# A change to a kernel

A Trainium2 kernel in raw Bass. Each change is traced through the code before it is run; then its result is given, and at the end why.

## The inputs

From the reference program:

~~~python
kernel_name = 'mk_hybrid_d1_jaxref_r8_01a65c'
~~~

The reference program's inputs, by name, type and shape:

~~~text
L0_attn_a_x: float32 [2, 2048, 128]
L0_attn_b_qkv_w: float32 [128, 384]
L0_attn_b_c1: float32 []
L0_attn_b_c2: float32 []
L0_attn_b_conv1_w: float32 [4, 1, 3]
L0_attn_b_gn_g: float32 [4]
L0_attn_b_gn_b: float32 [4]
L0_attn_b_conv2_w: float32 [1, 4, 3]
L0_attn_b_conv2_b: float32 [1]
L0_attn_b_ch_w1: float32 [128, 32]
L0_attn_b_ch_b1: float32 [32]
L0_attn_b_ch_w2: float32 [32, 128]
L0_attn_b_ch_b2: float32 [128]
L0_attn_b_proj_w: float32 [128, 128]
L0_attn_b_proj_b: float32 [128]
L0_ffn_wqkv: float32 [2, 128, 1536]
L0_ffn_q_scale: float32 [2, 64]
L0_ffn_k_scale: float32 [2, 64]
L0_ffn_wo: float32 [2, 512, 128]
L0_ffn_ln_g: float32 [2, 128]
L0_ffn_ln_b: float32 [2, 128]
L0_ffn_w1: float32 [2, 128, 682]
L0_ffn_b1: float32 [2, 682]
L0_ffn_w2: float32 [2, 341, 128]
L0_ffn_b2: float32 [2, 128]
~~~

## The kernel

This version passes the check below. Parts that the changes do not touch are left out, as marked.

~~~python
from contextlib import ExitStack
import numpy as np
import concourse.bass as bass
from concourse import mybir
F32 = mybir.dt.float32
BF16 = mybir.dt.bfloat16
F32R = mybir.dt.float32r
ALU = mybir.AluOpType
ACT = mybir.ActivationFunctionType
AX = mybir.AxisListType
NB, N, D = 2, 2048, 128
NT = N // 128
NH, DH, W = 8, 64, 64
HID = 341
CW = [114, 114, 113]
C0 = [0, 114, 228]
CH = 512
NCH = NB * N // CH
EPS = 1e-5
NF = 3
NEG = -1e30
class Op:
    def __init__(self, eng, fn, waits):
        self.eng, self.fn, self.waits, self.mark, self.table = eng, fn, waits, None, False
class Load:
    def __init__(self, sem, value):
        self.sem, self.value = sem, value
class Queues:
    def __init__(self):
        self.q = {e: [] for e in ("sync", "tensor", "vector", "scalar", "gpsimd")}
        self.dma_sems = 0
# ... lines 32 to 45 left out
    def last(self):
        return [[o for o in q if not o.table][-1:] for e, q in self.q.items() if e != "sync"]
    def emit(self, block, sems):
# ... lines 49 to 59 left out
        def run(eng, name):
            seen = {}
            for o in self.q[name]:
                for w in o.waits:
                    key, value = (w.eng, w.mark) if isinstance(w, Op) else (id(w.sem), w.value)
                    if seen.get(key, 0) >= value:
                        continue
                    seen[key] = value
                    eng.wait_ge(sems[w.eng] if isinstance(w, Op) else w.sem, value)
                ins = o.fn(eng)
                if o.mark is not None:
                    ins.then_inc(sems[name], 1)
# ... lines 72 to 77 left out
    def __init__(self, n, start=None):
        self.n, self.i, self.held = n, 0, [start] * n
    def take(self):
        k = self.i % self.n
        self.i += 1
        return k, self.held[k]
    def free(self, k, *ops):
        self.held[k] = list(ops)
def build(nc, a, out):
    ctx = ExitStack()
    with ctx:
        def sb(name, shape, dt=F32):
            return ctx.enter_context(nc.sbuf_tensor(name, shape, dt))
        def sem(name):
            return ctx.enter_context(nc.semaphore(name))
        sems = {e: sem("c_" + e) for e in ("sync", "tensor", "vector", "scalar", "gpsimd")}
        Q = Queues()
        def T(fn, *w):
            return Q.op("tensor", fn, *w)
        def V(fn, *w):
            return Q.op("vector", fn, *w)
        def A(fn, *w):
            return Q.op("scalar", fn, *w)
        def G(fn, *w):
            return Q.op("gpsimd", fn, *w)
        def tables():
            A(lambda e: e.preload_act_table_set("natural_log_exp_and_others")).table = True
        n_loads = [0]
        def load(pairs, *w):
            s = sem(f"d{n_loads[0]}")
            n_loads[0] += 1
            for dst, src in pairs:
                Q.op("sync", lambda e, dst=dst, src=src: e.dma_start(dst, src).then_inc(s, 16), *w)
                w = ()
            return Load(s, 16 * len(pairs))
        yT = sb("yT", [128, NB, N])
        HH = sb("HH", [128, NB, N + 4], F32R)
        HL = sb("HL", [128, NB, N + 4], F32R)
        TB = sb("TB", [128, 2, 2, NT, 2, DH])
        wqh = sb("wqh", [128, 3 * NH * DH], F32R)
        wql = sb("wql", [128, 3 * NH * DH], F32R)
        wo = sb("wo", [128, 4, D])
        w1 = sb("w1", [128, 2 * HID])
        w2 = sb("w2", [114, 3, D])
        wb = sb("wb", [128, 3 * D])
        wp = sb("wp", [128, D])
        cw1 = sb("cw1", [128, 32])
        cw2 = sb("cw2", [32, D])
        cst = sb("cst", [128, 7, 128])
        cenr = sb("cenr", [128, 128], F32R)
        mk = sb("mk", [128, 3, 384], BF16)
        idb = sb("idb", [128, 128], BF16)
        sel = sb("sel", [8, 8, 128], BF16)
        qks = sb("qks", [128, 2, 2, DH])
        b1c = sb("b1c", [114, 2, 6])
        b1r = sb("b1r", [114, 6])
        vec = sb("vec", [128, 64])
        cstv = sb("cstv", [128, 4])
        ident, cen, avg, sdn, sup, edn, eup = (cst[:, i, :] for i in range(7))
        PS = ctx.enter_context(nc.psum_tensor("PS", [128, 8, 512], F32))
        xsave = nc.dram_tensor("xsave", (128, NB * N), F32, kind="Internal").ap()
        scopes = []
        names = [0]
        def arena(n, shape, dt=F32, parts=128):
            names[0] += 1
            t = scopes[-1].enter_context(nc.sbuf_tensor(f"t{names[0]}", [parts] + list(shape), dt))
            return t[tuple(slice(None) for _ in range(len(shape) + 1))]
        def phase(f):
            def g(*args):
                scopes.append(ExitStack())
                with scopes[-1]:
                    r = f(*args)
                scopes.pop()
                return r
            return g
        def halves(out, a, b, w, more=(), last=True):
            (ah, al), (bh, bl) = a, b
            T(lambda e: e.matmul(out, ah, bh, start=not more, stop=False, skip_group_check=True), w)
            T(lambda e: e.matmul(out, ah, bl, start=False, stop=False, skip_group_check=True))
            return T(lambda e: e.matmul(out, al, bh, start=False, stop=last, skip_group_check=True))
        def split(hi, lo, src, e_hi, e_lo, *w):
            o = e_hi(lambda e: (e.copy if e_hi is A else e.tensor_copy)(hi, src), *w)
            return [o, e_lo(lambda e: e.tensor_tensor(lo, src, hi.bitcast(F32) if hi.dtype == F32R else hi,
                                                      ALU.subtract), o, *w)]
        xs = [ExitStack(), None]
        def take_x():
            names[0] += 1
            xs[1] = xs[0].enter_context(nc.sbuf_tensor(f"x{names[0]}", [128, NB, N], F32))
        take_x()
        scopes.append(ExitStack())
        xtok = arena(0, [NB * NT, D])
        mkf = arena(0, [1152])
        self32 = arena(0, [1024], F32, 8)
        xd = a["L0_attn_a_x"].rearrange("b (t p) d -> p (b t) d", p=128)
        ld_cst = load([(cst[:, :, :], a["c_f32"])])
        ld_x = [load([(xtok[:, 8 * i:8 * i + 8, :], xd[:, 8 * i:8 * i + 8, :])]) for i in range(4)]
        ld_mk = load([(mkf, a["c_mask"]), (self32, a["c_sel"])])
        bc = lambda ap, n: ap.rearrange("(o n) -> o n", o=1).to_broadcast([128, n])
        ld_tb = load([(TB[:, 1, :, :, :, :].rearrange("p a b c d -> p (a b c d)"), a["c_rope"]),
                      (qks[:, :, 0, :], a["L0_ffn_q_scale"].rearrange("(o l) d -> o l d", o=1).to_broadcast([128, 2, DH])),
                      (qks[:, :, 1, :], a["L0_ffn_k_scale"].rearrange("(o l) d -> o l d", o=1).to_broadcast([128, 2, DH]))])
        col = lambda ap: ap.rearrange("(p o) -> p o", o=1)
        small = []
        for l in range(2):
            small += [(vec[:, l:l + 1], col(a["L0_ffn_ln_g"][l])), (vec[:, 2 + l:3 + l], col(a["L0_ffn_ln_b"][l])),
                      (vec[:, 4 + l:5 + l], col(a["L0_ffn_b2"][l]))]
            for g in range(2):
                for i in range(3):
                    s0 = HID * g + C0[i]
                    small.append((b1c[0:CW[i], l, 3 * g + i:3 * g + i + 1], col(a["L0_ffn_b1"][l, s0:s0 + CW[i]])))
        small += [(vec[:, 6:7], col(a["L0_attn_b_proj_b"])), (vec[:, 7:8], col(a["L0_attn_b_ch_b2"])),
# ... lines 189 to 195 left out
                  (cw1[:, :], a["L0_attn_b_ch_w1"]), (cw2[:, :], a["L0_attn_b_ch_w2"])]
        ld_small = load(small)
        wait_attn_w = [None]
        wait_ffn_w = [None]
        def load_attn_w(l, stage, *w):
            ld = load([(stage, a["L0_ffn_wqkv"][l]),
                       (wo[:, :, :], a["L0_ffn_wo"][l].rearrange("(c p) d -> p c d", p=128))], *w)
            wait_attn_w[0] = [ld] + split(wqh[:, :], wql[:, :], stage, V, G, ld, *w)
        def load_ffn_w(l, *w):
            wait_ffn_w[0] = load([(w1[:, :], a["L0_ffn_w1"][l])] +
                                 [(w2[0:CW[i], i, :], a["L0_ffn_w2"][l, C0[i]:C0[i] + CW[i], :]) for i in range(3)], *w)
        load_ffn_w(0)
        tables()
        t0 = V(lambda e: e.tensor_copy(mk[:, :, :].rearrange("p a b -> p (a b)"), mkf), ld_mk)
        t1 = V(lambda e: e.tensor_copy(idb[:, :], ident), ld_cst)
        t2 = V(lambda e: e.tensor_copy(sel[:, :, :].rearrange("p a b -> p (a b)"), self32), ld_mk)
        t3 = V(lambda e: e.memset(cstv[:, 0:1], EPS))
        t4 = V(lambda e: e.memset(cstv[:, 1:2], -64.0))
        t5 = V(lambda e: e.tensor_copy(cenr[:, :], cen), ld_cst)
        k_consts = [t0, t1, t2, t3, t4, t5]
        eps_ap = cstv[:, 0:1]
        def barrier():
            return Q.last()
        ring = Ring(8)
        x_parts = []
        for g in range(8):
            k, held = ring.take()
            for j in range(4):
                mm = T(lambda e, g=g, j=j, k=k: e.transpose(PS[:, k, j * 128:(j + 1) * 128], xtok[:, 4 * g + j, :], ident),
                       ld_cst, ld_x[g // 2], held)
            dst = xs[1][:, g // 4, (g % 4) * 512:(g % 4 + 1) * 512]
            x_parts.append(V(lambda e, k=k, dst=dst: e.tensor_copy(dst, PS[:, k, :]), mm))
        scopes.pop().close()
        def chunk(t, c):
            return t[:, c // 4, (c % 4) * CH:(c % 4 + 1) * CH]
        def layernorm(ready, banks, put, more=lambda: None):
            sq = [arena(CH, [CH]) for _ in range(3)]
            rs = [arena(CH, [CH]) for _ in range(3)]
            free = banks.held[1]
            ps, rsq, rrs = banks, Ring(3, free), Ring(3, free)
            done = []
            held = []
            late = []
            for c in range(NCH + 3):
                if c < NCH:
                    more()
                    kc, h = ps.take()
                    T(lambda e, c=c, kc=kc: e.matmul(PS[:, kc, :], cenr[:, :], chunk(HH, c), start=True, stop=False),
                      ready[c], h, t5)
                    m1 = T(lambda e, c=c, kc=kc: e.matmul(PS[:, kc, :], cenr[:, :], chunk(HL, c), start=False, stop=True))
                    ks, h = rsq.take()
                    s1 = A(lambda e, kc=kc, ks=ks: e.activation(sq[ks], PS[:, kc, :], ACT.Square), m1, h)
                    held.append((c, kc, ks, s1))
                if late:
                    done.append(late.pop()())
                if 2 <= c < NCH + 2:
                    cc, kc, ks, s1 = held[c - 2]
# ... lines 253 to 255 left out
                    kr, h = rrs.take()
                    s2 = A(lambda e, kv=kv, kr=kr: e.activation(rs[kr], PS[:, kv, :], ACT.Ln, bias=eps_ap), m2, h, t3)
                    ps.free(kv, s2)
                    s3 = A(lambda e, kr=kr: e.activation(rs[kr], rs[kr], ACT.Exp, scale=-0.5), s2)
                    v, rest = put(cc, PS[:, kc, :], rs[kr], s3)
                    ps.free(kc, v)
                    rrs.free(kr, v)
                    late.append(rest)
            return done
        @phase
        def self_attention(ready):
            xT = xs[1]
            bar = barrier()
            ntok = arena(0, [NT, 128])
            nf = [arena(0, [128]) for _ in range(3)]
            nh = [arena(0, [128], F32R) for _ in range(3)]
            nl = [arena(0, [128], F32R) for _ in range(3)]
            E = [arena(0, [1024]) for _ in range(2)]
# ... lines 274 to 278 left out
            def sequence(b):
# ... lines 280 to 290 left out
                def scores(m, h):
# ... lines 292 to 297 left out
                    ex[m, h] = A(lambda e: e.activation(
                        E[h], PS[:, 2 * h:2 * h + 2, :].rearrange("p a b -> p (a b)"),
                        ACT.Exp, bias=cstv[:, 1:2], accum_out=zz[:, 2 * (m % 3) + h:2 * (m % 3) + h + 1]),
                        mm, lows.get((m - 1, h)), scl.get(m - 3), t4, bar)
                    hs = slice(h * 1024, (h + 1) * 1024)
                    lows[m, h] = split(Eh[m % 3][:, hs], El[m % 3][:, hs], E[h], A, V, ex[m, h], pv.get(m - 3))
                def normalise(m):
                    q = m % 3
                    s = V(lambda e: e.tensor_tensor(zz[:, 6 + q:7 + q], zz[:, 2 * q:2 * q + 1], zz[:, 2 * q + 1:2 * q + 2],
                                                    ALU.add), ex[m, 0], ex[m, 1], scl.get(m - 3))
                    r = V(lambda e: e.reciprocal(zz[:, 9 + q:10 + q], zz[:, 6 + q:7 + q]), s)
                    f = V(lambda e: e.tensor_scalar(nf[q], ntok[:, m, :], zz[:, 9 + q:10 + q], None, ALU.mult),
                          r, tr[m // 4], pv.get(m - 3), scl.get(m - 3))
                    scl[m] = split(nh[q], nl[q], nf[q], V, V, f)
                def weighted(m, h):
                    for j in (2 * h, 2 * h + 1):
                        js = slice(j * 512, (j + 1) * 512)
                        (ah, al), (bh, bl) = (nh[m % 3], nl[m % 3]), (Eh[m % 3][:, js], El[m % 3][:, js])
                        o = PS[:, 4 + j, :]
                        w = [scl[m], lows[m, j // 2], tr]
                        T(lambda e, o=o, ah=ah, bh=bh: e.matmul(o, ah, bh, start=(m == 0), stop=False), w)
                        T(lambda e, o=o, ah=ah, bl=bl: e.matmul(o, ah, bl, start=False, stop=False))
                        mm = T(lambda e, o=o, al=al, bh=bh: e.matmul(o, al, bh, start=False, stop=(m == NT - 1)))
                    pv[m] = mm
                for m in range(NT + 2):
                    for h in range(2):
                        if m < NT:
                            scores(m, h)
                        if m >= 2:
                            weighted(m - 2, h)
                    if m < NT:
                        normalise(m)
                for j in range(4):
                    dst = xT[:, b, j * 512:(j + 1) * 512]
                    out_ops.append(V(lambda e, j=j, dst=dst: e.tensor_tensor(dst, PS[:, 4 + j, :], dst, ALU.add),
                                     pv[NT - 1]))
            ld_w = load([(stage, a["L0_ffn_wqkv"][0]),
                         (wo[:, :, :], a["L0_ffn_wo"][0].rearrange("(c p) d -> p c d", p=128))], bar)
            sequence(0)
            wait_attn_w[0] = [ld_w] + split(wqh[:, :], wql[:, :], stage, V, G, ld_w, bar)
            sequence(1)
            return out_ops
        def shift(ready, done, n):
            for c in range(len(done), min(NCH, len(done) + n)):
                b, n0 = c // 4, (c % 4) * CH
                w = ready[c:c + 2]
                z = [V(lambda e, t=t, b=b: e.tensor_scalar(t[64:128, b, 0:1], vec[64:128, 0:1], 0.0, None, ALU.mult),
                       w, ld_small) for t in (HH, HL)] if n0 == 0 else None
                o = split(HH[0:64, b, n0:n0 + CH], HL[0:64, b, n0:n0 + CH], yT[0:64, b, n0:n0 + CH], V, V, w)
                o2 = split(HH[64:128, b, n0 + 1:n0 + 1 + CH], HL[64:128, b, n0 + 1:n0 + 1 + CH],
                           yT[64:128, b, n0:n0 + CH], A, V, w)
                done.append([o, o2, z, done[-1][1:] if c % 4 else None])
        def plain(src, ready, free):
            return [split(chunk(HH, c), chunk(HL, c), chunk(src, c), A, V if c % 2 else G, ready[c], free)
                    for c in range(NCH)]
        @phase
        def local_attention(l, ready, saved):
            bar = [barrier(), saved]
            h_ready = []
            shift(ready, h_ready, 2)
            sq = arena(1024, [NH * 2, DH])
            qn = arena(1024, [NH * 2, DH])
            ta = [arena(1024, [NH * 2, DH]) for _ in range(2)]
            tc = arena(1024, [NH * 2, DH])
            ss = arena(64, [2, 32])
            RQ = 8
            qH = arena(0, [4, RQ * 128 + 64], BF16)
            qL = arena(0, [4, RQ * 128 + 64], BF16)
            kH = arena(0, [4, RQ * 128 + 64], BF16)
            kL = [arena(0, [4, 128], BF16) for _ in range(4)]
            va = [arena(1024, [4, 256]) for _ in range(3)]
            PT = [arena(384, [2, 192]) for _ in range(6)]
            ND = [[arena(768, [2, 2, 192]) for _ in range(2)] for _ in range(2)]
            mx = [arena(8, [8]) for _ in range(2)]
            mT = arena((RQ * 128 + 64) // 2, [RQ * 128 + 64], BF16, 8)
            lnd = [arena(256, [2, 128]) for _ in range(2)]
            ot = [arena(512, [4, 128]) for _ in range(2)]
            ones = [V(lambda e, i=i: e.memset(va[i][:, :, 64:192], 1.0), bar) for i in range(3)]
            zk = V(lambda e: e.memset(kH[:, :, 0:64], 0.0), bar)
            ra, rm, rs, rv = Ring(3, bar), Ring(2, bar), Ring(2, bar), Ring(1, bar)
            rqn, rta, rtc, rsq, rss = Ring(1, bar), Ring(2, bar), Ring(1, bar), Ring(1, bar), Ring(2, bar)
            rkL, rva, rPT, rmx, rlnd, rot = (Ring(4, bar), Ring(3, bar), Ring(6, bar), Ring(2, bar), Ring(2, bar),
                                             Ring(2, bar))
            wait_w = wait_attn_w[0]
            R = {}
            tiles = [(b, t) for b in range(NB) for t in range(NT)]
            nt = len(tiles)
            def project(i):
                b, t = tiles[i]
                ops = []
                banks = []
                for x in range(2):
                    k, h = ra.take()
                    ts, xsl = slice(t * 128, (t + 1) * 128), slice(x * 512, (x + 1) * 512)
                    ops.append(halves(PS[:, k, :], (HH[:, b, ts], HL[:, b, ts]), (wqh[:, xsl], wql[:, xsl]),
                                      [h, h_ready[i // 4], wait_w, bar]))
# ... lines 394 to 398 left out
            def norms(i):
                ops, banks, ks, a1 = R["p", i]
                kss, h2 = rss.take()
                v1 = V(lambda e: e.tensor_reduce(ss[:, kss, 0:16], sq, AX.X, ALU.add), a1, h2)
                rsq.free(ks, v1)
                v2 = V(lambda e: e.tensor_scalar(ss[:, kss, 0:16], ss[:, kss, 0:16], 1e-24, None, ALU.max), v1)
                a2 = A(lambda e: e.activation(ss[:, kss, 16:32], ss[:, kss, 0:16], ACT.Ln), v2)
                a3 = A(lambda e: e.activation(ss[:, kss, 16:32], ss[:, kss, 16:32], ACT.Exp, scale=-0.5), a2)
                R["ss", i] = (kss, a3)
            def rope(i):
# ... lines 409 to 412 left out
                v3 = [V(lambda e, x=x: e.tensor_tensor(
                    qn[:, 8 * x:8 * x + 8, :], PS[:, banks[x], :].rearrange("p (a b) -> p a b", b=DH),
                    ss[:, kss, 16 + 8 * x:24 + 8 * x].rearrange("p (a o) -> p a o", o=1).to_broadcast([128, NH, DH]), ALU.mult),
                    a3, h) for x in range(2)]
                ra.free(banks[0], v3[0])
# ... lines 418 to 421 left out
                qv = qn.rearrange("p (x h) d -> p x h d", x=2)
                tab = lambda c: TB[:, l, c, t, :, :].rearrange("p x (o d) -> p x o d", o=1).to_broadcast([128, 2, NH, DH])
                v4 = V(lambda e: e.tensor_tensor(ta[ka].rearrange("p (x h) d -> p x h d", x=2), qv, tab(0), ALU.mult),
                       v3, h, tb_ready)
# ... lines 426 to 434 left out
            def turn(i, x):
# ... lines 436 to 446 left out
                if x == 0:
# ... lines 448 to 455 left out
                    ra.free(k, o)
                else:
                    kk, h = rkL.take()
                    o = split(kH[:, :, 64 + c0:192 + c0], kL[kk], src, A, V, mm, w, h)
                    if i % RQ == RQ - 1:
                        if t < NT - 1:
                            o.append(A(lambda e: e.copy(kH[:, :, 0:64], src[:, :, 64:128]), mm, w, o))
                        else:
                            o.append(V(lambda e: e.memset(kH[:, :, 0:64], 0.0), w, o))
                    R["k", i] = (kk, o)
# ... lines 466 to 468 left out
            def maxima(i, n):
                g, s = divmod(n, 2)
                b, t = tiles[i]
                c0 = (i % RQ) * 128
                k, h = rm.take()
                need = [R["q", i], R["k", i][1], R["k", i - 1][1] if i else zk]
                T(lambda e: e.matmul(PS[:, 3 + k, 0:384], idb[:, :], mk[:, 0 if t else 1, :], start=True, stop=False,
                                     skip_group_check=True), h, k_consts)
                for c in range(2):
                    mm = T(lambda e, c=c: e.matmul(PS[:, 3 + k, 192 * c:192 * c + 192],
                                                   qH[64 * s:64 * s + 64, 2 * g + c, c0:c0 + 128],
                                                   kH[64 * s:64 * s + 64, 2 * g + c, c0:c0 + 192],
                                                   start=False, stop=True, skip_group_check=True), need)
                if n == 0:
                    R["mx", i] = [rmx.take(), []]
                (km, h), lst = R["mx", i]
                v = V(lambda e: e.tensor_reduce(mx[km][:, 4 * g + s:4 * g + s + 3:2],
                                                PS[:, 3 + k, 0:384].rearrange("p (a b) -> p a b", b=192), AX.X, ALU.max,
                                                negate=True), mm, h)
                rm.free(k, v)
                lst.append(v)
                if n == 3:
                    R["Mw", i] = mm
            def turn_maxima(i):
                (km, _), lst = R.pop(("mx", i))
                k, h = ra.take()
                mm = T(lambda e: e.transpose(PS[0:8, k, 0:128], mx[km], ident), lst, h)
                rmx.free(km, mm)
                c0 = (i % RQ) * 128
                w = [bar, R.get(("S", i - RQ)), R.get(("S", i - RQ - 1))]
                o = [A(lambda e: e.copy(mT[:, c0:c0 + 128], PS[0:8, k, 0:128]), mm, w)]
                if i % RQ == 0 and i > 0:
                    o.append(A(lambda e: e.copy(mT[:, RQ * 128:RQ * 128 + 64], PS[0:8, k, 0:64]), mm, w))
                ra.free(k, o)
                R["m", i] = o
            def values(i):
                b, t = tiles[i]
                k, h = ra.take()
                ts = slice(t * 128, (t + 1) * 128)
                mm = halves(PS[:, k, :], (HH[:, b, ts], HL[:, b, ts]), (wqh[:, 1024:1536], wql[:, 1024:1536]),
                            [h, h_ready[i // 4], wait_w, bar])
                kv, h = rva.take()
                src = PS[:, k, :].rearrange("p (a s d) -> p a s d", s=2, d=DH)
                o = [A(lambda e, s=s: e.copy(va[kv][:, :, 192 * s:192 * s + 64], src[:, :, s, :]), mm, h, ones)
                     for s in range(2)]
                ra.free(k, o)
                R["v", i] = (kv, o)
            def scores(i, n):
                g, s = divmod(n, 2)
                b, t = tiles[i]
                nq = 192 if t < NT - 1 else 128
                c0 = (i % RQ) * 128
                kk, okt = R["k", i]
                need = [R["q", i], R["m", i], okt]
                if nq == 192:
                    need += [R["q", i + 1], R["m", i + 1]]
                k, h = rs.take()
                T(lambda e: e.matmul(PS[:, 5 + k, 0:384], idb[:, :], mk[:, 2, :], start=True, stop=False,
                                     skip_group_check=True), h, k_consts)
                for c in range(2):
                    T(lambda e, c=c: e.matmul(PS[:, 5 + k, 192 * c:192 * c + nq], sel[:, 4 * g + 2 * c + s, :],
                                              mT[:, c0:c0 + nq], start=False, stop=False, skip_group_check=True), need)
                rows = slice(64 * s, 64 * s + 64)
                for c in range(2):
                    p = 2 * g + c
                    kh, kl = kH[rows, p, 64 + c0:192 + c0], kL[kk][rows, p, :]
                    qh, ql = qH[rows, p, c0:c0 + nq], qL[rows, p, c0:c0 + nq]
                    for x, y in ((kh, qh), (kh, ql), (kl, qh)):
                        mm = T(lambda e, c=c, x=x, y=y: e.matmul(PS[:, 5 + k, 192 * c:192 * c + nq], x, y, start=False,
                                                                 stop=True, skip_group_check=True), need)
                kp, h = rPT.take()
                src = PS[:, 5 + k, 0:384].rearrange("p (a b) -> p a b", b=192)[:, :, 0:nq]
                ae = A(lambda e: e.activation(PT[kp][:, :, 0:nq], src, ACT.Exp), mm, h)
                rs.free(k, ae)
                R["e", i, n] = (kp, ae)
                if n == 3:
                    rkL.free(kk, mm)
                    R["S", i] = mm
            def gather(i, n):
                g, s = divmod(n, 2)
                b, t = tiles[i]
                nq = 192 if t < NT - 1 else 128
                kv, ov = R["v", i]
                kp, ae = R.pop(("e", i, n))
                k, h = rv.take()
                for c in range(2):
                    mm = T(lambda e, c=c: e.matmul(PS[:, 7 + k, 192 * c:192 * c + nq],
                                                   va[kv][:, 2 * g + c, 128 * s:128 * s + 128],
                                                   PT[kp][:, c, 0:nq],
                                                   start=True, stop=True, skip_group_check=True), h, ae, ov)
                rPT.free(kp, mm)
                if n == 3:
                    rva.free(kv, mm)
                nd, old = ND[g][i % 2], ND[g][(i + 1) % 2]
                w = R.get(("nd", i - 1, g)), R.get(("nd", i - 2, g)), bar
                lo, hi = slice(64 * s, 64 * s + 64), slice(64 - 64 * s, 128 - 64 * s)
                src = PS[:, 7 + k, 0:384].rearrange("p (a b) -> p a b", b=192)[:, :, 0:nq]
                cp = [A(lambda e: e.copy(nd[lo, 0, :, 0:nq], src[lo, :, :]), mm, w),
                      A(lambda e: e.copy(nd[lo, 1, :, 0:nq], src[hi, :, :]), mm, w)]
                rv.free(k, cp)
                R["cp", i, n] = cp
            def finish(i, g):
# ... lines 571 to 573 left out
                if t:
                    cp = [V(lambda e: e.tensor_tensor(nd[:, :, :, 0:64], nd[:, :, :, 0:64], old[:, :, :, 128:192], ALU.add),
                            cp)]
                kl, h = rlnd.take()
                a1 = A(lambda e: e.activation(lnd[kl], nd[:, 1, :, 0:128], ACT.Ln), cp, h)
                a2 = A(lambda e: e.activation(lnd[kl], lnd[kl], ACT.Exp, scale=-1.0), a1)
# ... lines 580 to 587 left out
            def project_out(i):
                b, t = tiles[i]
                (ko, _), lst = R.pop(("ot", i))
                k, h = ra.take()
                for j in range(4):
                    mm = T(lambda e, j=j: e.matmul(PS[:, k, 0:128], wo[:, j, :], ot[ko][:, j, :],
                                                   start=(j == 0), stop=(j == 3)), h, lst, wait_w)
                rot.free(ko, mm)
                dst = yT[:, b, t * 128:(t + 1) * 128]
                o = V(lambda e: e.tensor_tensor(dst, PS[:, k, 0:128], dst, ALU.add), mm, bar)
                ra.free(k, o)
                R["out", i] = o
            for s in range(nt + 7):
                shift(ready, h_ready, 1)
                def on(lag):
                    return 0 <= s - lag < nt
# ... lines 604 to 644 left out
        def T_last(Q):
            return Q.q["tensor"][-1]
# ... lines 647 to 668 left out
            def put(c, ps, rs, w):
                k, h = rnf.take()
                v = V(lambda e: e.tensor_tensor(nf[k], ps, rs, ALU.mult), w, h)
                def rest():
                    o = split(chunk(HH, c), chunk(HL, c), nf[k], A, G, v)
                    rnf.free(k, o)
                    return o
                return v, rest
# ... lines 677 to 691 left out
            def second(c, items):
                k, h = r2.take()
                for i, (kh, v) in enumerate(items):
                    mm = halves(PS[:, 6 + k, :], (w2h[0:CW[i], i, :], w2l[0:CW[i], i, :]),
                                (hh[kh][0:CW[i], :], hl[kh][0:CW[i], :]), [h, v, fold], more=i > 0, last=i == 2)
                    rh.free(kh, mm)
                dst = chunk(yT, c)
                o = V(lambda e: e.scalar_tensor_tensor(dst, PS[:, 6 + k, :], vec[:, 4 + l:5 + l], dst, ALU.add, ALU.add),
                      mm)
                r2.free(k, o)
                done.append(o)
                return mm
# ... lines 704 to 729 left out
                        def parts(kf=kf, wd=wd, v=v, items=items):
                            kh, h = rh.take()
                            o = split(hh[kh][0:wd, :], hl[kh][0:wd, :], hf[kf][0:wd, :], A, V, v, h)
                            rf.free(kf, o)
                            items.append((kh, o))
# ... lines 735 to 768 left out
        def weighted_values(ready):
            xT = xs[1]
            bar = barrier()
            TT = NB * NT
# ... lines 773 to 793 left out
            for j in range(TT // 2 + 1):
                if j < TT // 2:
# ... lines 796 to 811 left out
                    g1 = G(lambda e, q=q, dv=dv: e.tensor_tensor(dm[q], dv[:, :, 0, :], dv[:, :, 1, :], ALU.mult), a1, h)
                if late:
                    i, p, a0_, g0_ = late.pop()
                    sg = st[:, 2:4, 2 * i:2 * i + 2].rearrange("p a b -> p b a")
                    v4 = V(lambda e, p=p, sg=sg: e.tensor_reduce(sg, d2[p].rearrange("p (a c) b -> p a c b", c=2), AX.X,
# ... lines 817 to 819 left out
                    seq += [v4, v5]
                late.append((j, q, a2, g1))
            seq.append(V(lambda e: e.tensor_copy(st[:, 0:2, :].rearrange("p a b -> p b a"),
                                                 PS[:, 7, 0:2 * TT].rearrange("p (t a) -> p t a", a=2)), mm, bar))
            sums = []
            for c in range(NCH):
                sums.append(A(lambda e, c=c: e.activation(vs[c % 2], chunk(yT, c), ACT.Copy, accum_out=ysum[:, c:c + 1]),
                              ready[c], bar, sums[-2:]))
            c1, c2 = vec[:, 9:10], vec[:, 10:11]
            prev = [seq + [bar]]
            def V1(fn, *more):
                prev[0] = V(fn, prev[0], *more)
                return prev[0]
            mq, mkk, sq2, sk2, sqk = (st[:, i, :] for i in range(5))
            i127 = 1.0 / 127
            V1(lambda e: e.tensor_tensor(w[:, 0, :], mq, mkk, ALU.mult))
            V1(lambda e: e.tensor_scalar(w[:, 0, :], w[:, 0, :], 2.0, c1, ALU.mult, ALU.add))
            V1(lambda e: e.tensor_scalar(w[:, 1, :], sqk, 2.0 * i127, c2, ALU.mult, ALU.add))
            V1(lambda e: e.tensor_tensor(w[:, 0, :], w[:, 0, :], w[:, 1, :], ALU.mult))
            V1(lambda e: e.tensor_tensor(w[:, 1, :], mq, mq, ALU.mult))
            V1(lambda e: e.tensor_tensor(w[:, 2, :], mkk, mkk, ALU.mult))
            V1(lambda e: e.scalar_tensor_tensor(w[:, 1, :], w[:, 1, :], c1, w[:, 2, :], ALU.add, ALU.add))
# ... lines 842 to 844 left out
            V1(lambda e: e.tensor_scalar(w[:, 1, :], w[:, 1, :], 1e-7, None, ALU.add))
            V1(lambda e: e.reciprocal(w[:, 2, :], w[:, 1, :]))
            V1(lambda e: e.tensor_tensor(w[:, 0, :], w[:, 0, :], w[:, 2, :], ALU.mult))
            va_ = V1(lambda e: e.tensor_tensor(w[:, 3, :], w[:, 0, :], w[:, 0, :], ALU.mult))
            def neighbours(src, nch, bank, *wait):
                view = lambda ap: ap.rearrange("p (c b t) -> p c b t", b=NB, t=NT)
                s = view(src)
                ops = []
                for d, (m, ed) in enumerate(((sdn, edn), (sup, eup))):
                    o = PS[:, bank + d, 0:nch * TT]
                    ov = view(o)
                    T(lambda e, o=o, m=m: e.matmul(o, m, src, start=True, stop=False, skip_group_check=True), wait)
                    for c in range(nch):
                        for b in range(NB):
                            do = ov[:, c, b, 1:NT] if d == 0 else ov[:, c, b, 0:NT - 1]
                            di = s[:, c, b, 0:NT - 1] if d == 0 else s[:, c, b, 1:NT]
                            mm = T(lambda e, do=do, di=di, ed=ed: e.matmul(do, ed, di, start=False, stop=True,
                                                                          skip_group_check=True))
                    ops.append(mm)
                return ops
            nb = neighbours(w[:, 3, :], 1, 3, va_, bar)
            for c in range(4):
                wc = lambda k: vec[:, 12 + 3 * c + k:13 + 3 * c + k]
                V1(lambda e, c=c: e.tensor_scalar(h4[:, c, :], w[:, 3, :], vec[:, 13 + 3 * c:14 + 3 * c], None, ALU.mult))
                for k, d in ((0, 0), (2, 1)):
                    V1(lambda e, c=c, k=k, d=d: e.scalar_tensor_tensor(
                        h4[:, c, :], PS[:, 3 + d, 0:TT], vec[:, 12 + 3 * c + k:13 + 3 * c + k], h4[:, c, :],
                        ALU.mult, ALU.add), nb)
            g5 = lambda ap: ap.rearrange("p (g c) (b t) -> p g c b t", g=2, b=NB)
            def group_mean(src, bank, *more):
                for g in range(2):
                    for b in range(NB):
                        V1(lambda e, g=g, b=b: e.tensor_reduce(sm[:, 2 * g + b:2 * g + b + 1], g5(src)[:, g, :, b, :],
                                                               AX.XY, ALU.add), *more)
                m = T(lambda e: e.matmul(PS[:, bank, 0:4], avg, sm[:, 0:4], start=True, stop=True), prev[0])
                return V1(lambda e: e.tensor_scalar(sm[:, 4:8], PS[:, bank, 0:4], 1.0 / 32, None, ALU.mult), m)
            group_mean(h4, 5)
            for g in range(2):
                for b in range(NB):
                    hv = g5(h4)[:, g, :, b, :]
                    V1(lambda e, g=g, b=b, hv=hv: e.tensor_scalar(hv, hv, sm[:, 4 + 2 * g + b:5 + 2 * g + b], None,
# ... lines 886 to 890 left out
            for g in range(2):
                for b in range(NB):
                    hv = g5(h4)[:, g, :, b, :]
                    V1(lambda e, g=g, b=b, hv=hv: e.tensor_scalar(hv, hv, sm[:, 12 + 2 * g + b:13 + 2 * g + b], None,
# ... lines 895 to 900 left out
            for c in range(4):
                V1(lambda e, c=c: e.scalar_tensor_tensor(w[:, 3, :], h4[:, c, :], vec[:, 33 + 3 * c:34 + 3 * c], w[:, 3, :],
                                                         ALU.mult, ALU.add))
                for k, d in ((0, 0), (2, 1)):
                    V1(lambda e, c=c, k=k, d=d: e.scalar_tensor_tensor(
                        w[:, 3, :], PS[:, 3 + d, c * TT:(c + 1) * TT], vec[:, 32 + 3 * c + k:33 + 3 * c + k], w[:, 3, :],
                        ALU.mult, ALU.add), nb)
            v = V1(lambda e: e.tensor_reduce(sm[:, 16:18], ysum.rearrange("p (b c) -> p b c", b=NB), AX.X, ALU.add), sums)
            v = V1(lambda e: e.tensor_scalar(sm[:, 16:18], sm[:, 16:18], 1.0 / N, None, ALU.mult))
            m = T(lambda e: e.matmul(PS[0:32, 5, 0:2], cw1[:, :], sm[:, 16:18], start=True, stop=True), v)
# ... lines 911 to 926 left out
            H = {}
# ... lines 928 to 964 left out
        @phase
        def normed(ready, twice=False):
            bar = barrier()
            def put(c, ps, rs, w):
                v = V(lambda e: e.tensor_tensor(chunk(yT, c), ps, rs, ALU.mult), w, bar)
                return v, lambda: [v, split(chunk(HH, c), chunk(HL, c), chunk(yT, c), A, G, v) if twice else None]
            return layernorm(plain(xs[1], ready, bar), Ring(8, bar), put)
# ... lines 972 to 986 left out
        bar = barrier()
# ... lines 988 to 991 left out
        for g in range(8):
            for j in range(4):
                mm = T(lambda e, g=g, j=j: e.transpose(PS[:, g, j * 128:(j + 1) * 128],
                                                       chunk(xs[1], g)[:, j * 128:(j + 1) * 128], ident), r[g], bar)
            o = (V if g % 2 else A)(lambda e, g=g: (e.tensor_copy if g % 2 else e.copy)(
                ob[g].rearrange("p a b -> p (a b)"), PS[:, g, :]), mm, bar)
            Q.op("sync", lambda e, g=g: e.dma_start(od[:, 4 * g:4 * g + 4, :], ob[g]).then_inc(s_out, 16), o)
# ... lines 999 to 1003 left out
def rope_tables():
    f = np.float32
    half = np.arange(0, DH, 2, dtype=f)
    inv = (f(1.0) / np.power(f(10000.0), half / f(DH))).astype(f)
    t = np.arange(N, dtype=f)
    fr = (t[:, None] * inv[None, :]).astype(f).astype(np.float64)
    base = ((half + f(0.4 * DH)) / f(1.4 * DH)).astype(f).astype(np.float64)
    sc = base[None, :] ** ((t.astype(np.float64) - N // 2) / (W // 2))[:, None]
    c, s = np.cos(fr), np.sin(fr)
    dup = lambda x: np.concatenate([x, x], -1)
    sgn = lambda x: np.concatenate([x, -x], -1)
    C = np.stack([dup(8 * c * sc), dup(c / sc)], 1)
    S = np.stack([sgn(8 * s * sc), sgn(s / sc)], 1)
    tab = np.stack([C, S], 0).astype(f).reshape(2, NT, 128, 2, DH)
    return np.ascontiguousarray(tab.transpose(2, 0, 1, 3, 4)).reshape(128, -1)
def constants():
    f = np.float32
    I = np.eye(128, dtype=f)
    sdn = np.zeros((128, 128), f)
    sdn[np.arange(127), np.arange(1, 128)] = 1
    edn = np.zeros((128, 128), f)
    edn[127, 0] = 1
    cst = np.stack([I, I - f(1 / 128), np.full((128, 128), 1 / 128, f), sdn, sdn.T, edn, edn.T], 1)
    i = np.arange(128)[:, None]
    c = np.arange(192)[None, :]
    j = c - 64
    okq = (j <= i) & (i <= j + W)
    okq &= (np.floor_divide(j, W) >= i // W - 1)
    mq = np.where(okq, 0, NEG).astype(f)
    mq0 = np.where(okq & (j >= 0), 0, NEG).astype(f)
    jj, qq = np.arange(128)[:, None], np.arange(192)[None, :]
    okt = (jj <= qq) & (qq <= jj + W) & (jj // W >= qq // W - 1)
    mt = np.where(okt, 0, NEG).astype(f)
    mask = np.concatenate([mq, mq, mq0, mq0, mt, mt], 1)
    sel = np.zeros((8, 8, 128), f)
    for h in range(8):
        sel[h, h] = 1
    return {"c_f32": np.ascontiguousarray(cst), "c_mask": np.ascontiguousarray(mask), "c_sel": sel.reshape(8, 1024),
            "c_rope": rope_tables()}
_INS = ['L0_attn_a_x', 'L0_attn_b_qkv_w', 'L0_attn_b_c1', 'L0_attn_b_c2', 'L0_attn_b_conv1_w', 'L0_attn_b_gn_g',
        'L0_attn_b_gn_b', 'L0_attn_b_conv2_w', 'L0_attn_b_conv2_b', 'L0_attn_b_ch_w1', 'L0_attn_b_ch_b1',
        'L0_attn_b_ch_w2', 'L0_attn_b_ch_b2', 'L0_attn_b_proj_w', 'L0_attn_b_proj_b', 'L0_ffn_wqkv', 'L0_ffn_q_scale',
        'L0_ffn_k_scale', 'L0_ffn_wo', 'L0_ffn_ln_g', 'L0_ffn_ln_b', 'L0_ffn_w1', 'L0_ffn_b1', 'L0_ffn_w2', 'L0_ffn_b2']
def kernel(**inputs):
    import numpy as _np
    import concourse.bacc as _bacc
    from concourse import mybir as _mybir
    from concourse.bass_utils import run_bass_kernel_spmd as _run
    nc = _bacc.Bacc("TRN2", target_bir_lowering=False, num_devices=1)
    arrays, args = {}, {}
    given = {n: _np.ascontiguousarray(inputs[n]) for n in _INS}
    for n in ('L0_attn_b_c1', 'L0_attn_b_c2'):
        given[n] = given[n].reshape(1)
    given.update(constants())
    for name, v in given.items():
        arrays[f"in_{name}"] = v
        args[name] = nc.dram_tensor(f"in_{name}", v.shape, _mybir.dt.from_np(v.dtype), kind="ExternalInput").ap()
    out = nc.dram_tensor("out_x", (NB, N, D), F32, kind="ExternalOutput").ap()
# ... lines 1062 to 1065 left out
~~~

## The check

Each version is built for the chip and then run in the instruction-level simulator with its race detector on. The run must end, and the outputs must be finite and agree with the reference within bounds. A version can fail by a data race, a semaphore race, a deadlock, NaN or inf, wrong values, a read of memory that it has not written, or a refusal by the build. The simulator fills memory that was never written with NaN and refuses most reads of bytes that still belong to an earlier tile.

## Change 1, to the kernel above

~~~diff
--- before.py
+++ after.py
@@ -125,9 +125,11 @@
         cw2 = sb("cw2", [32, D])
         cst = sb("cst", [128, 7, 128])
         cenr = sb("cenr", [128, 128], F32R)
-        mk = sb("mk", [128, 3, 384], BF16)
+        mk = sb("mk", [128, 2, 384], BF16)
         idb = sb("idb", [128, 128], BF16)
-        sel = sb("sel", [8, 8, 128], BF16)
+        sel = sb("sel", [74, 8, 128], BF16)
+        mwin = sb("mwin", [74, 192], BF16)
+        mid = sb("mid", [64, 256], BF16)
         qks = sb("qks", [128, 2, 2, DH])
         b1c = sb("b1c", [114, 2, 6])
         b1r = sb("b1r", [114, 6])
@@ -166,12 +168,13 @@
         take_x()
         scopes.append(ExitStack())
         xtok = arena(0, [NB * NT, D])
-        mkf = arena(0, [1152])
-        self32 = arena(0, [1024], F32, 8)
+        mkf = arena(0, [768])
+        self32 = arena(0, [1024 + 192], F32, 74)
+        mid32 = arena(0, [256], F32, 64)
         xd = a["L0_attn_a_x"].rearrange("b (t p) d -> p (b t) d", p=128)
         ld_cst = load([(cst[:, :, :], a["c_f32"])])
         ld_x = [load([(xtok[:, 8 * i:8 * i + 8, :], xd[:, 8 * i:8 * i + 8, :])]) for i in range(4)]
-        ld_mk = load([(mkf, a["c_mask"]), (self32, a["c_sel"])])
+        ld_mk = load([(mkf, a["c_mask"]), (self32, a["c_sel"]), (mid32, a["c_mid"])])
         bc = lambda ap, n: ap.rearrange("(o n) -> o n", o=1).to_broadcast([128, n])
         ld_tb = load([(TB[:, 1, :, :, :, :].rearrange("p a b c d -> p (a b c d)"), a["c_rope"]),
                       (qks[:, :, 0, :], a["L0_ffn_q_scale"].rearrange("(o l) d -> o l d", o=1).to_broadcast([128, 2, DH])),
@@ -206,13 +209,10 @@
                                  [(w2[0:CW[i], i, :], a["L0_ffn_w2"][l, C0[i]:C0[i] + CW[i], :]) for i in range(3)], *w)
         load_ffn_w(0)
         tables()
-        t0 = V(lambda e: e.tensor_copy(mk[:, :, :].rearrange("p a b -> p (a b)"), mkf), ld_mk)
         t1 = V(lambda e: e.tensor_copy(idb[:, :], ident), ld_cst)
-        t2 = V(lambda e: e.tensor_copy(sel[:, :, :].rearrange("p a b -> p (a b)"), self32), ld_mk)
         t3 = V(lambda e: e.memset(cstv[:, 0:1], EPS))
         t4 = V(lambda e: e.memset(cstv[:, 1:2], -64.0))
         t5 = V(lambda e: e.tensor_copy(cenr[:, :], cen), ld_cst)
-        k_consts = [t0, t1, t2, t3, t4, t5]
         eps_ap = cstv[:, 0:1]
         def barrier():
             return Q.last()
@@ -225,6 +225,11 @@
                        ld_cst, ld_x[g // 2], held)
             dst = xs[1][:, g // 4, (g % 4) * 512:(g % 4 + 1) * 512]
             x_parts.append(V(lambda e, k=k, dst=dst: e.tensor_copy(dst, PS[:, k, :]), mm))
+        t0 = V(lambda e: e.tensor_copy(mk[:, :, :].rearrange("p a b -> p (a b)"), mkf), ld_mk)
+        t2 = V(lambda e: e.tensor_copy(sel[:, :, :].rearrange("p a b -> p (a b)"), self32[:, 0:1024]), ld_mk)
+        t6 = V(lambda e: e.tensor_copy(mwin[:, :], self32[:, 1024:1216]), ld_mk)
+        t7 = V(lambda e: e.tensor_copy(mid[:, :], mid32), ld_mk)
+        k_consts = [t0, t1, t2, t3, t4, t5, t6, t7]
         scopes.pop().close()
         def chunk(t, c):
             return t[:, c // 4, (c % 4) * CH:(c % 4 + 1) * CH]
@@ -345,7 +350,7 @@
                        w, ld_small) for t in (HH, HL)] if n0 == 0 else None
                 o = split(HH[0:64, b, n0:n0 + CH], HL[0:64, b, n0:n0 + CH], yT[0:64, b, n0:n0 + CH], V, V, w)
                 o2 = split(HH[64:128, b, n0 + 1:n0 + 1 + CH], HL[64:128, b, n0 + 1:n0 + 1 + CH],
-                           yT[64:128, b, n0:n0 + CH], A, V, w)
+                           yT[64:128, b, n0:n0 + CH], V if c % 2 else A, V, w)
                 done.append([o, o2, z, done[-1][1:] if c % 4 else None])
         def plain(src, ready, free):
             return [split(chunk(HH, c), chunk(HL, c), chunk(src, c), A, V if c % 2 else G, ready[c], free)
@@ -365,18 +370,20 @@
             qL = arena(0, [4, RQ * 128 + 64], BF16)
             kH = arena(0, [4, RQ * 128 + 64], BF16)
             kL = [arena(0, [4, 128], BF16) for _ in range(4)]
-            va = [arena(1024, [4, 256]) for _ in range(3)]
-            PT = [arena(384, [2, 192]) for _ in range(6)]
+            va = [arena(1024, [4, 256]) for _ in range(2)]
+            PT = [arena(384, [2, 192]) for _ in range(5)]
             ND = [[arena(768, [2, 2, 192]) for _ in range(2)] for _ in range(2)]
             mx = [arena(8, [8]) for _ in range(2)]
-            mT = arena((RQ * 128 + 64) // 2, [RQ * 128 + 64], BF16, 8)
+            mT = arena(0, [RQ, 192], BF16, 74)
+            mT_rest = V(lambda e: e.tensor_copy(mT, mwin[:, 0:192].rearrange("p (o n) -> p o n", o=1)
+                                                .to_broadcast([74, RQ, 192])), bar)
             lnd = [arena(256, [2, 128]) for _ in range(2)]
             ot = [arena(512, [4, 128]) for _ in range(2)]
-            ones = [V(lambda e, i=i: e.memset(va[i][:, :, 64:192], 1.0), bar) for i in range(3)]
+            ones = [V(lambda e, i=i: e.memset(va[i][:, :, 64:192], 1.0), bar) for i in range(2)]
             zk = V(lambda e: e.memset(kH[:, :, 0:64], 0.0), bar)
             ra, rm, rs, rv = Ring(3, bar), Ring(2, bar), Ring(2, bar), Ring(1, bar)
             rqn, rta, rtc, rsq, rss = Ring(1, bar), Ring(2, bar), Ring(1, bar), Ring(1, bar), Ring(2, bar)
-            rkL, rva, rPT, rmx, rlnd, rot = (Ring(4, bar), Ring(3, bar), Ring(6, bar), Ring(2, bar), Ring(2, bar),
+            rkL, rva, rPT, rmx, rlnd, rot = (Ring(4, bar), Ring(2, bar), Ring(5, bar), Ring(2, bar), Ring(2, bar),
                                              Ring(2, bar))
             wait_w = wait_attn_w[0]
             R = {}
@@ -496,9 +503,9 @@
                 rmx.free(km, mm)
                 c0 = (i % RQ) * 128
                 w = [bar, R.get(("S", i - RQ)), R.get(("S", i - RQ - 1))]
-                o = [A(lambda e: e.copy(mT[:, c0:c0 + 128], PS[0:8, k, 0:128]), mm, w)]
-                if i % RQ == 0 and i > 0:
-                    o.append(A(lambda e: e.copy(mT[:, RQ * 128:RQ * 128 + 64], PS[0:8, k, 0:64]), mm, w))
+                o = [A(lambda e: e.copy(mT[0:8, i % RQ, 0:128], PS[0:8, k, 0:128]), mm, w, mT_rest)]
+                if i > 0:
+                    o.append(A(lambda e: e.copy(mT[0:8, (i - 1) % RQ, 128:192], PS[0:8, k, 0:64]), mm, w, mT_rest))
                 ra.free(k, o)
                 R["m", i] = o
             def values(i):
@@ -523,11 +530,13 @@
                 if nq == 192:
                     need += [R["q", i + 1], R["m", i + 1]]
                 k, h = rs.take()
-                T(lambda e: e.matmul(PS[:, 5 + k, 0:384], idb[:, :], mk[:, 2, :], start=True, stop=False,
-                                     skip_group_check=True), h, k_consts)
                 for c in range(2):
                     T(lambda e, c=c: e.matmul(PS[:, 5 + k, 192 * c:192 * c + nq], sel[:, 4 * g + 2 * c + s, :],
-                                              mT[:, c0:c0 + nq], start=False, stop=False, skip_group_check=True), need)
+                                              mT[:, i % RQ, 0:nq], start=True, stop=False, skip_group_check=True),
+                      need, h, k_consts)
+                T(lambda e: e.matmul(PS[:, 5 + k, 0:384].rearrange("p (a b) -> p a b", b=192)[:, :, 64:128],
+                                     mid[:, 0:128], mid[:, 128:256].rearrange("p (a b) -> p a b", b=64),
+                                     start=False, stop=False, skip_group_check=True))
                 rows = slice(64 * s, 64 * s + 64)
                 for c in range(2):
                     p = 2 * g + c
@@ -854,12 +863,10 @@
                     o = PS[:, bank + d, 0:nch * TT]
                     ov = view(o)
                     T(lambda e, o=o, m=m: e.matmul(o, m, src, start=True, stop=False, skip_group_check=True), wait)
-                    for c in range(nch):
-                        for b in range(NB):
-                            do = ov[:, c, b, 1:NT] if d == 0 else ov[:, c, b, 0:NT - 1]
-                            di = s[:, c, b, 0:NT - 1] if d == 0 else s[:, c, b, 1:NT]
-                            mm = T(lambda e, do=do, di=di, ed=ed: e.matmul(do, ed, di, start=False, stop=True,
-                                                                          skip_group_check=True))
+                    do = ov[:, :, :, 1:NT] if d == 0 else ov[:, :, :, 0:NT - 1]
+                    di = s[:, :, :, 0:NT - 1] if d == 0 else s[:, :, :, 1:NT]
+                    mm = T(lambda e, do=do, di=di, ed=ed: e.matmul(do, ed, di, start=False, stop=True,
+                                                                  skip_group_check=True))
                     ops.append(mm)
                 return ops
             nb = neighbours(w[:, 3, :], 1, 3, va_, bar)
@@ -1031,14 +1038,22 @@
     okq &= (np.floor_divide(j, W) >= i // W - 1)
     mq = np.where(okq, 0, NEG).astype(f)
     mq0 = np.where(okq & (j >= 0), 0, NEG).astype(f)
-    jj, qq = np.arange(128)[:, None], np.arange(192)[None, :]
-    okt = (jj <= qq) & (qq <= jj + W) & (jj // W >= qq // W - 1)
-    mt = np.where(okt, 0, NEG).astype(f)
-    mask = np.concatenate([mq, mq, mq0, mq0, mt, mt], 1)
-    sel = np.zeros((8, 8, 128), f)
+    mask = np.concatenate([mq, mq, mq0, mq0], 1)
+    late, early = np.tril(np.ones((64, 64), f), -1), np.triu(np.ones((64, 64), f), 1)
+    sel = np.zeros((74, 8, 128), f)
     for h in range(8):
         sel[h, h] = 1
-    return {"c_f32": np.ascontiguousarray(cst), "c_mask": np.ascontiguousarray(mask), "c_sel": sel.reshape(8, 1024),
+    sel[8:72, :, 0:64] = early[:, None, :]
+    sel[8:72, :, 64:128] = late[:, None, :]
+    sel[72, :, 64:128] = 1
+    sel[73, :, 0:64] = 1
+    mwin = np.zeros((74, 192), f)
+    mwin[8:72, 0:64] = mwin[8:72, 128:192] = NEG * np.eye(64, dtype=f)
+    mwin[72, 0:64] = mwin[73, 128:192] = NEG
+    eye = (NEG * np.eye(64)).astype(f)
+    mid = np.concatenate([late, early, eye, eye], 1)
+    sel = np.concatenate([sel.reshape(74, 1024), mwin], 1)
+    return {"c_f32": np.ascontiguousarray(cst), "c_mask": np.ascontiguousarray(mask), "c_sel": sel, "c_mid": mid,
             "c_rope": rope_tables()}
 _INS = ['L0_attn_a_x', 'L0_attn_b_qkv_w', 'L0_attn_b_c1', 'L0_attn_b_c2', 'L0_attn_b_conv1_w', 'L0_attn_b_gn_g',
         'L0_attn_b_gn_b', 'L0_attn_b_conv2_w', 'L0_attn_b_conv2_b', 'L0_attn_b_ch_w1', 'L0_attn_b_ch_b1',
~~~

### Trace

1. The diff in order.
 - `mk` goes from 3 to 2 masks. `sel` grows to 74 rows. `mwin` [74,192] and `mid` [64,256] are new BF16 tensors.
 - The staging tiles become `mkf` [768], `self32` 74×1216 and `mid32` 64×256, and `ld_mk` has three transfers.
 - `t0` and `t2` move after the transposes, `t6` and `t7` are added, and `k_consts` is rebuilt.
 - In `shift`, the upper-half copy alternates Vector and Scalar.
 - `va` and `rva` go from 3 to 2, `PT` and `rPT` from 6 to 5. `mT` becomes [74, RQ, 192], with a fill `mT_rest`.
 - `turn_maxima` writes slot `i % RQ` and the tail of slot `(i-1) % RQ`.
 - `scores` drops the mask matmul. The `sel` matmuls get `start=True`, and a `mid` matmul is added, in banks 5 and 6.
 - `neighbours` merges its loop into one matmul per direction.
 - The host constants are rebuilt.

2. Are the new constants written before use? `t6` copies `self32[:, 1024:1216]` and `t7` copies `mid32`, both after `ld_mk`, whose value is 16 × 3 pairs. The host `sel` is 74 × (1024+192) = 74×1216, which matches `self32`; `c_mid` is 64×256. The mask has 4×192 = 768 columns, which matches `mkf`. All the copies are queued before `scopes.pop().close()`, and the later `barrier()` takes the last Vector op, now `t7`, so the staging bytes are covered. How `kernel` passes it on is partly left out.

3. Space: per partition, persistent growth is −768 + 384 + 512 = +128 bytes. The local attention phase loses 4096 (`va`) and 1536 (`PT`), and `mT` grows from 2176 to 3072. The net is a decrease there. The staging scope changes by −1536 + 768 + 1024 = +256 bytes. Growth is small and the whole total cannot be formed.

4. Does the mask algebra reproduce `okt`? For queries 0..63 and keys 0..63, `early[r,jj]=1` for r<jj, so jj>qq gets NEG. Keys 64..127 get NEG from row 72. For queries 128..191, keys 0..63 get NEG from row 73, and keys 64..127 get `late`, r>jj', so qq>jj+64. For queries 64..127, `mid` supplies `late` for low keys and `early` for high keys. The old mask is matched when every term is summed.

5. Is `mT` initialised and guarded? `mT_rest` fills 74 rows × 8 × 192 after `bar`. Both Scalar copies wait on `mT_rest`, and `scores` waits on `R["m", i]`. For i=0 only slot 0 columns 0:128 are written; i=1 fills slot 0 columns 128:192. For i=8, slot 0 is overwritten after `("S", 0)`, and slot 7's tail after `("S", -1)`, which is None. Slot 7 is first used by tile 7, so this is right. For i=9, slot 0's tail waits on `("S", 0)`. Rows 8:74 are never rewritten. For tile 15, `nq` is 128, so its tail is not read. These waits close the slot reuse.

6. Are two `va` slots and five `PT` slots enough? `Ring.take` returns the holder known at construction, so a free must be queued before the slot is retaken. The stage order of the driving loop in `local_attention` is among the left-out lines, so nothing can be concluded.

7. The `shift` hunk: for odd c the high part uses `e.tensor_copy` on Vector and the low part is a Vector subtract waiting on `o`. `split` selects the method with `e_hi is A`. Both operands are on partitions 64:128. This is sound.

8. `neighbours`: for nch=1 the output is [128,1,2,15] inside the bank, for nch=4 [128,4,2,15]. The first matmul, `start=True`, covers `0:nch * TT`, so every later column has its bit set and accumulates. The merge adds the same terms; `di` has the same counts as `do`.

9. `scores` in detail. For i=0, n=0, k=0 in bank 5, nq=192. The old first instruction was one `start=True` matmul over columns 0:384; everything else followed with `start=False`. Now the order is:
 - c=0: `sel` matmul into columns 0:192, `start=True`.
 - c=1: `sel` matmul into columns 192:384, `start=True`.
 - `mid` matmul into 64:128 and 256:320, `start=False`.
 - three products per c, `start=False`.
 Does the second `start=True` harm the first half? The Trainium skill's PSUM page states that the flag clears the written bits of the whole 2 KiB bank on the written quadrants, whichever bytes are written. Both halves are in one 512-float bank, and both write all 128 partitions.

10. Following the bits: after c=0, columns 0:192 are set. The c=1 start clears all 512 and sets 192:384. `mid` then finds 64:128 clear and overwrites it, losing the negated row maxima there; at 256:320 it adds. The first product for c=0, `kh`×`qh`, finds 0:64 and 128:192 clear and overwrites both the maxima term and the NEG window. At 64:128 it adds to the `mid` mask. The c=1 half is right. The same happens in bank 6 and for each i, g, s, so half of the heads lose their terms. `skip_group_check=True` means the group check is not there to stop it.

11. Are the resulting values finite? Columns 0:64 of c=0 are now unmasked, so keys up to 127 meet query 0. `rope_tables` gives q a factor `8 * c * sc` and k `c / sc`, with `sc = base ** ((t - 1024) / 32)` and smallest base 25.6/89.6 ≈ 0.286. At a query 127 positions before its key, the ratio is 0.286^(−127/32) ≈ 144, then about 106, 81, 62 for the next frequencies. With normalised q and k (`norms` takes the −0.5 power of the sum of squares) and scales near 1, a pair term is about 0.022. The spread of such a score is roughly 8 × 0.022 × 220 ≈ 39. Float32 Exp overflows above about 88, a little over two spreads. Thousands of such pairs exist over 32 tiles and several heads.

12. Consequence: `ae` writes `PT` = Exp of these scores with no maximum subtracted, so inf is expected. `gather` multiplies it by `va` and its ones columns; the denominator becomes inf. `finish` takes Ln and then Exp with scale −1, giving 0, and a numerator of inf times 0 is NaN if the left-out lines multiply them. Without overflow, the unmasked future keys would still give wrong finite values.

13. Weighing: the cleared bits in step 10 hold on every schedule, because Tensor matmuls run in program order. The ring sizes of step 6 remain open and only possible. Loss of the window mask with the large position ratios should first show as inf in the Exp output, then NaN; merely wrong values is the next likely outcome.

Verdict before the run: it produces NaN or inf (chance of passing: 6 in 100).

### Result

The version produced NaN or inf.

~~~text
NonfiniteError: dt.float32@PS_set+2560:[[4096, 128], [1, 384]]_acted has 9 nonfinite elements, 0.018310546875%
~~~

## Trying a fix

Step 10 found it. `PS_set+2560` is 5 × 512, bank 5, and `[1, 384]` is the Exp input of `scores`; 9 of the 49152 elements of the Exp output are nonfinite. Only the c=0 `sel` matmul may keep `start=True`, so that the c=1 matmul overwrites clear columns without clearing the first half's bits.

~~~diff
--- before.py
+++ after.py
@@ -533,5 +533,5 @@
                 for c in range(2):
                     T(lambda e, c=c: e.matmul(PS[:, 5 + k, 192 * c:192 * c + nq], sel[:, 4 * g + 2 * c + s, :],
-                                              mT[:, i % RQ, 0:nq], start=True, stop=False, skip_group_check=True),
+                                              mT[:, i % RQ, 0:nq], start=(c == 0), stop=False, skip_group_check=True),
                       need, h, k_consts)
                 T(lambda e: e.matmul(PS[:, 5 + k, 0:384].rearrange("p (a b) -> p a b", b=192)[:, :, 64:128],
~~~

The c=0 start clears the bank's bits; c=1 then overwrites its clear columns, and `mid` and the products add onto set bits in both halves, with `nq` 192 or 128. The mask algebra of step 4 then holds. No space or wait changes. The remaining risk is a fault hidden so far, likely only in the two `va` or five `PT` slots, whose driving loop is left out, or in the `c_mid` input. Chance of passing: 90 in 100.

The patched version failed with a data race.

~~~text
PsumBankConflict: PSUM bank conflict (core 0): PE WRITE(PS) and the earlier PE WRITE(PS) both use PSUM bank 6, partitions 0-31, and nothing orders them: the earlier instruction is PE instruction #985 and engine PE is only synchronized with PE instructions through #957. PSUM collision: two Tensor Engine matmuls from different row tiles (stationary operands at SBUF partitions 0 and 64, tiling mode 64x128) write the same PSUM bank quadrant (partitions 0-127 and 0-127) without ordering. The PE array runs different row tiles of one tiling mode concurrently; on trn2 this is NRT error 1004 (PSUM_COLLISION) at 4 or more fp32 columns per matmul and silently wrong sums at 1-2 columns. Order the two with a semaphore wait, or put them on different banks. (neuron-cc's scheduler fences such pairs, in a pass concourse does not run; Tile serializes the accesses to each PSUM bank.)
[cut]
~~~

### A second try, on top of the first

The NaN or inf is gone; the run shows a second fault that it hid. The cut message names bank 6, where `scores` with s=1 writes, and stationary operands at partitions 0 and 64 in mode 64x128. The added `mid` matmul contracts over 64 rows from partition 0. The products behind it use `kH[rows, ...]` from partition 64, also 64 rows, with no wait between. They are two row tiles of one mode writing one bank, and queue order does not separate them. The removed mask matmul used 128 rows of `idb`; `sel` has 74 rows, more than a 64-row tile. A repair can take `mid` out of the 64-row mode, or fence it. Padding `mid` with zero rows to 128 restores the shape that the passing version ran, adds no term and needs no wait. `maxima` already uses 128 rows.

~~~diff
--- before.py
+++ after.py
@@ -130,5 +130,5 @@
         sel = sb("sel", [74, 8, 128], BF16)
         mwin = sb("mwin", [74, 192], BF16)
-        mid = sb("mid", [64, 256], BF16)
+        mid = sb("mid", [128, 256], BF16)
         qks = sb("qks", [128, 2, 2, DH])
         b1c = sb("b1c", [114, 2, 6])
@@ -171,5 +171,5 @@
         mkf = arena(0, [768])
         self32 = arena(0, [1024 + 192], F32, 74)
-        mid32 = arena(0, [256], F32, 64)
+        mid32 = arena(0, [256], F32)
         xd = a["L0_attn_a_x"].rearrange("b (t p) d -> p (b t) d", p=128)
         ld_cst = load([(cst[:, :, :], a["c_f32"])])
@@ -1052,5 +1052,5 @@
     mwin[72, 0:64] = mwin[73, 128:192] = NEG
     eye = (NEG * np.eye(64)).astype(f)
-    mid = np.concatenate([late, early, eye, eye], 1)
+    mid = np.pad(np.concatenate([late, early, eye, eye], 1), ((0, 64), (0, 0)))
     sel = np.concatenate([sel.reshape(74, 1024), mwin], 1)
     return {"c_f32": np.ascontiguousarray(cst), "c_mask": np.ascontiguousarray(mask), "c_sel": sel, "c_mid": mid,
~~~

With 128 rows `mid` spans the whole array, as `idb` did before the same products in the passing version, so the 64-row pair at partitions 0 and 64 disappears. Zero rows leave the sums alone. The bytes per partition stay at 512 for `mid` and 1024 for `mid32`, and `c_mid` becomes 128×256 on both sides. Remaining risks are the 74-row `sel` matmuls before the products and, likely only if the left-out loop needs more slots, `va` or `PT`. Chance of passing: 85 in 100.

The patched version passed the check.

The pass confirms both repairs together; the patched version was not run on a chip. It cures the fault by shape, with no added wait: `mid` leaves the 64-row tile and keeps the change. A Tensor wait before the products was another place. The first forecast's "likely only in the two `va` or five `PT` slots" guessed at left-out lines; the hidden fault was in `mid`. "The NaN or inf is gone" rested on a stopped run; the pass shows it.

## Why change 1 failed

The Trainium skill's PSUM page gives the first rule: a starting matmul clears the written bits of its whole 2 KiB bank on the quadrants it writes, even at disjoint columns. One `start=True` matmul over 0:384 protected the old kernel.

The same page gives the second rule: matmuls from different row tiles of one tiling mode may not write one bank and quadrant at the same time, and software must order them. The old mask matmul through `idb` took 128 rows, so it was no 64-row tile beside the products.

A chip would be harmed by both. The page measured the clearing on trn2, with wrong sums and no error. It also measured the row-tile collision there: error 1004 at four or more fp32 columns per matmul. `mid` writes 128 columns and each product 128 or 192.

The trace in hindsight. The verdict was right. Steps 9 and 10 decided it and hold; step 11 made the overflow plausible, and its deciding figures recount: ratio 144, spread about 39, limit about 88. Its second ratio is about 107, not 106, which changes nothing. The message stops at the Exp output, so step 12's chain to NaN was not reached. Step 6 rested on left-out lines; the patched version keeps two `va` and five `PT` slots and passed, which settles that doubt for the check. Step 2's `t7` as the op that the later barrier takes rests on unseen lines too. The trace did not ask which array rows `mid` uses when s is 1: rows 0:64 against products on 64:128, in one bank. The second run stopped on that.

To carry over. When one full-width starting matmul is replaced by several that share a PSUM bank and quadrants, follow the written bits through the bank: a second `start=True` clears the first group's bits even at disjoint columns, so what is still to be added there overwrites instead. Then compare the row tiles: matmuls from different row tiles of one tiling mode into one bank and quadrant, here 64-row operands at partitions 0 and 64, need a wait or an explicit drain between them, different banks or quadrants, or a change of row tile or tile size for one of them.
